# Moving one gather tile per block pair from the Pool queue's indirect DMA to register-addressed row DMAs on the sync queue

A Trainium2 kernel in raw Bass, reviewed for correctness before it was run.

## The reference

~~~python
import numpy as np
import jax
import jax.numpy as jnp
def _softmax(x, axis=-1):
    return jax.nn.softmax(x, axis=axis)
def _gelu(x):
    return jax.nn.gelu(x, approximate=True)
def _silu(x):
    return jax.nn.silu(x)
def _sigmoid(x):
    return jax.nn.sigmoid(x)
def _layernorm(x, axis=-1, eps=1e-05):
    m = jnp.mean(x, axis=axis, keepdims=True)
    v = jnp.var(x, axis=axis, keepdims=True)
    return (x - m) / jnp.sqrt(v + eps)
def _scatter_add(tgt, idx, src, axis=0):
    return tgt.at[idx].add(src)
def _segment_sum(src, seg, n):
    return jax.ops.segment_sum(src, seg, n)
kernel_name = 'mk_gnn_preln_d2_gnn_r8_53c5c5'
def setup_inputs(seed: int=0):
    np.random.seed(seed)
    _w = jnp.asarray
    def _rec_inputs():
        import jax
        import jax.numpy as jnp
        _gk = jax.random.key(seed)
        x = -0.000202 + 1 * jax.random.normal(jax.random.fold_in(_gk, 1), (12500, 64), jnp.float32)
        _s = jax.random.randint(jax.random.fold_in(_gk, 2), (200000,), 0, 12500, jnp.int32)
        _d = jax.random.randint(jax.random.fold_in(_gk, 3), (200000,), 0, 12500, jnp.int32)
        _loop = jnp.arange(12500, dtype=jnp.int32)
        src = jnp.concatenate([_s, _d, _loop])
        dst = jnp.concatenate([_d, _s, _loop])
        _o = jnp.argsort(dst, stable=True)
        src = src[_o]
        dst = dst[_o]
        edge_type_65 = jax.random.randint(jax.random.fold_in(_gk, 13), (412500,), 0, 65, jnp.int32)
        return (x, src, dst, edge_type_65)
    x, src, dst, edge_type_65 = _rec_inputs()
    def _L0_gnn_setup():
        import jax, jax.numpy as jnp
        import numpy as np
        N_SRC = 12500
        N_DST = 12500
        N_EDGES = 200000
        D = 64
        key = jax.random.key(seed)
        k1, k2, k3 = jax.random.split(key, 3)
        src_emb = jax.random.normal(k1, (N_SRC, D), dtype=jnp.float32)
        edge_src = jax.random.randint(k2, (N_EDGES,), 0, N_SRC, dtype=jnp.int64)
        edge_dst = jax.random.randint(k3, (N_EDGES,), 0, N_DST, dtype=jnp.int64)
        return {'src_emb': src_emb, 'edge_src': edge_src, 'edge_dst': edge_dst, 'n_dst': N_DST}
    _L0_gnn_all = _L0_gnn_setup()
    _L0_gnn_in = {k: v for k, v in _L0_gnn_all.items() if k in ()}
    del _L0_gnn_all
    def _L1_gnn_setup():
        import jax, jax.numpy as jnp
        import numpy as np
        N, E, D, R, L = (6250, 75000, 64, 65, 2)
        def _rgcn_conv(x, src, dst, edge_type, W_r, W_root, b):
            n, d = x.shape
            r = W_r.shape[0]
            seg = dst * r + edge_type
            msg = x[src]
            agg = jax.ops.segment_sum(msg, seg, num_segments=n * r).reshape(n, r, d)
            cnt = jax.ops.segment_sum(jnp.ones((msg.shape[0],), x.dtype), seg, num_segments=n * r).reshape(n, r, 1)
            mean = agg / jnp.maximum(cnt, 1.0)
            out = jnp.einsum('nrd,rdk->nk', mean, W_r)
            return out + x @ W_root + b
        key = jax.random.key(seed)
        ks = jax.random.split(key, 10)
        x = jax.random.normal(ks[0], (N, D), dtype=jnp.float32)
        edge_index = jax.random.randint(ks[1], (2, E), 0, N, dtype=jnp.int64)
        edge_type = jax.random.randint(ks[2], (E,), 0, R, dtype=jnp.int64)
        s = 1.0 / np.sqrt(D)
        W = jax.random.normal(ks[3], (L, R, D, D), dtype=jnp.float32) * s
        root = jax.random.normal(ks[4], (L, D, D), dtype=jnp.float32) * s
        bias = jax.random.normal(ks[5], (L, D), dtype=jnp.float32) * 0.01
        res_W = jax.random.normal(ks[6], (L, D, D), dtype=jnp.float32) * s
        res_b = jax.random.normal(ks[7], (L, D), dtype=jnp.float32) * 0.01
        return {'x': x, 'edge_index': edge_index, 'edge_type': edge_type, 'W': W, 'root': root, 'bias': bias, 'res_W': res_W, 'res_b': res_b}
    _L1_gnn_all = _L1_gnn_setup()
    _L1_gnn_in = {k: v for k, v in _L1_gnn_all.items() if k in ('W', 'root', 'bias', 'res_W', 'res_b')}
    del _L1_gnn_all
    return {'x': x, 'src': src, 'dst': dst, 'edge_type_65': edge_type_65, 'L1_gnn_W': _L1_gnn_in['W'], 'L1_gnn_root': _L1_gnn_in['root'], 'L1_gnn_bias': _L1_gnn_in['bias'], 'L1_gnn_res_W': _L1_gnn_in['res_W'], 'L1_gnn_res_b': _L1_gnn_in['res_b']}
def reference(x, src, dst, edge_type_65, L1_gnn_W, L1_gnn_root, L1_gnn_bias, L1_gnn_res_W, L1_gnn_res_b):
    import jax
    import jax.numpy as jnp
    def _L0_gnn_ref(src_emb, edge_src, edge_dst, n_dst):
        import jax, jax.numpy as jnp
        import numpy as np
        N_SRC = 12500
        N_DST = 12500
        N_EDGES = 200000
        D = 64
        n_src = src_emb.shape[0]
        ones = jnp.ones(edge_src.shape[0], dtype=src_emb.dtype)
        out_deg = jax.ops.segment_sum(ones, edge_src, num_segments=n_src)
        in_deg = jax.ops.segment_sum(ones, edge_dst, num_segments=n_dst)
        src_norm = jnp.clip(out_deg, 1.0) ** (-0.5)
        dst_norm = jnp.clip(in_deg, 1.0) ** (-0.5)
        h_src = src_emb * src_norm[:, None]
        msgs = h_src[edge_src]
        agg = jax.ops.segment_sum(msgs, edge_dst, num_segments=n_dst)
        return agg * dst_norm[:, None]
    def _L1_gnn_ref(x, edge_index, edge_type, W, root, bias, res_W, res_b):
        import jax, jax.numpy as jnp
        import numpy as np
        N, E, D, R, L = (6250, 75000, 64, 65, 2)
        def _rgcn_conv(x, src, dst, edge_type, W_r, W_root, b):
            n, d = x.shape
            r = W_r.shape[0]
            seg = dst * r + edge_type
            msg = x[src]
            agg = jax.ops.segment_sum(msg, seg, num_segments=n * r).reshape(n, r, d)
            cnt = jax.ops.segment_sum(jnp.ones((msg.shape[0],), x.dtype), seg, num_segments=n * r).reshape(n, r, 1)
            mean = agg / jnp.maximum(cnt, 1.0)
            out = jnp.einsum('nrd,rdk->nk', mean, W_r)
            return out + x @ W_root + b
        src, dst = (edge_index[0], edge_index[1])
        h = x
        for l in range(W.shape[0]):
            conv = _rgcn_conv(h, src, dst, edge_type, W[l], root[l], bias[l])
            conv = jax.nn.relu(conv)
            res = jax.nn.relu(h @ res_W[l] + res_b[l])
            h = conv + res
        return h
    edge_index = jnp.stack([src, dst])
    h = jnp.maximum(_layernorm(x, axis=-1), 0.0)
    x = x + _L0_gnn_ref(h, src, dst, 12500)
    h = jnp.maximum(_layernorm(x, axis=-1), 0.0)
    x = x + _L1_gnn_ref(h, edge_index, edge_type_65, L1_gnn_W, L1_gnn_root, L1_gnn_bias, L1_gnn_res_W, L1_gnn_res_b)
    return x
_drawn_inputs = setup_inputs
def setup_inputs(seed=0):
    import zlib
    import numpy as np
    out = dict(_drawn_inputs(seed))
    spreads = {}
    factors = {'L1_gnn_bias': 8.0, 'L1_gnn_res_b': 23.448}
    for name, (base, spread) in spreads.items():
        noise = np.random.default_rng([zlib.crc32(name.encode()), seed]).standard_normal(out[name].shape)
        drawn = base * np.exp(spread * noise) if base else spread * noise
        out[name] = jnp.asarray(drawn.astype(out[name].dtype))
    for name, factor in factors.items():
        out[name] = (out[name] * factor).astype(out[name].dtype)
    return out
~~~

## The kernel before

This version passed the check below.

Parts that the change does not touch are left out, as marked.

~~~python
import concourse.bass as bass
from concourse import mybir
from contextlib import ExitStack
P = 128
class Chain:
    def __init__(self, eng, sem):
        self.eng, self.sem, self.n, self.base = eng, sem, 0, 0
    def __call__(self, ins, wait_alone=None):
        self.n += 1
        ins.then_inc(self.sem, 1)
        if wait_alone:
            wait_alone(self.eng, self.sem, self.base + self.n)
        else:
            self.eng.wait_ge(self.sem, self.base + self.n)
    def enter(self, i, per):
        self.before, self.per = self.n, per
        self.base, self.n = i * per + self.before, 0
    def leave(self, rounds):
        assert self.n == self.per, (self.n, self.per)
        self.base, self.n = 0, self.before + rounds * self.per
def column_of(t, T):
    return (2 * t + 1) * P // (2 * T)
def gnn_kernel(nc, N, E, R, D, x, src, dst, etype, W, root, bias, res_W, res_b,
               tile_base, iota_row, part_col, ident_in, step_diff, out):
    f32, bf16, i32 = mybir.dt.float32, mybir.dt.bfloat16, mybir.dt.int32
    ALU, ACT, AX = mybir.AluOpType, mybir.ActivationFunctionType, mybir.AxisListType
    NB = -(-N // P)
    S = NB
    NBK = S + 2
    OFF = P + P // 2
    T = -(-E // (P * S))
    J = 3
    K = T // J
    SIGNS = 4
    ET = S * T
    FULL = E // P
    REST = E - FULL * P
    CH = -(-(ET + T) // P)
    ETP = CH * P
    RUN = P + 1
    RX = R + 2
    YW = RX * D
    BANK = 512
    YC = -(-YW // BANK)
    SG = 3
    YG = -(-YC // SG)
    EPS = 1e-5
    KR = K + 2
    assert T == J * K and S % 2 == 0 and NBK * P * RX < 1 << 24
    ctx = ExitStack()
    with ctx:
        def sb(name, shape, dt):
            return ctx.enter_context(nc.sbuf_tensor(name, shape, dt))
        def pb(name):
            return ctx.enter_context(nc.psum_tensor(name, [P, BANK], f32))
        def sem(name):
            return ctx.enter_context(nc.semaphore(name))
        h0_table = nc.dram_tensor("h0_table", [NBK * P, D], f32, kind="Internal").ap()
        y_table = [nc.dram_tensor(f"y_table{l}", [NBK * P * RX, D], f32, kind="Internal").ap()
                   for l in range(2)]
        key_row = nc.dram_tensor("key_row", [1 + ETP, P], f32, kind="Internal").ap()
        dump = nc.dram_tensor("dump", [P, 2, 16], f32, kind="Internal").ap()
        y_rows = [t.rearrange("(n r) d -> n (r d)", r=RX) for t in y_table]
        x_sb = sb("x_sb", [P, NBK, D], f32)
        src_i = sb("src_i", [P, ETP], i32)
        pair_i = sb("pair_i", [P, ETP], i32)
        dst_rel = sb("dst_rel", [P, ETP], f32)
        key_col = sb("key_col", [P, ETP], f32)
        w_sb = sb("w_sb", [P, ETP], f32)
        scr = sb("scr", [P, max(2 * ETP, NBK * (D + 1), J * KR * P)], f32)
        rows = sb("rows", [P, J, K, D + 1], f32)
        onehot = sb("onehot", [P, 2, K, P], f32)
        w_raw = sb("w_raw", [P, YW], f32)
        ystage = sb("ystage", [P, 2, SG * BANK], f32)
        w_parts = sb("w_parts", [P, 3, YW], bf16)
        agg_t = sb("agg_t", [P, 2, 2 * P], f32)
        brow = sb("brow", [1, 3 * D], f32)
        ones = sb("ones", [1, P], f32)
        idx_st = sb("idx_st", [P, J, K], i32)
        iota = sb("iota", [P, 2 * P], bf16)
        iota_f = sb("iota_f", [P, 2 * P], f32)
# ... lines 82 to 103 left out
        def flat(t):
            return t[:, :, :].rearrange("p a b -> p (a b)") if len(t.shape) == 3 \
                else t[:, :, :, :].rearrange("p a b c -> p (a b c)")
        w_scr = flat(w_parts).bitcast(f32)
        raw = {"src": w_scr[:, 0:ETP].bitcast(i32), "type": w_sb[:, :].bitcast(i32),
               "dst": scr[:, 0:ETP].bitcast(i32),
               "next": pair_i[:, :], "run": key_col[:, :].bitcast(i32)}
        f_src, f_pair, f_dst = w_scr[:, 0:ETP], w_sb[:, :], scr[:, 0:ETP]
        f_rel, f_key = scr[:, ETP:2 * ETP], w_raw[:, 0:ETP]
        f_next, f_run = pair_i[:, :].bitcast(f32), key_col[:, :]
        in_win = flat(rows)[:, 0:ETP // 2].bitcast(bf16)
        ordered = flat(onehot)[:, 0:ETP // 2].bitcast(bf16)
        src_lo = key_col[:, 0:ET].bitcast(bf16).rearrange("p (t b) -> p t b", b=2)
        src_hi = pair_i[:, 0:ET].bitcast(bf16).rearrange("p (t b) -> p t b", b=2)
        src_bits = dst_rel[:, :].bitcast(i32)
        lo_half = w_scr[:, ETP:ETP + ET // K * SIGNS]
        signs_sb = flat(rows)[:, ETP // 2:ETP // 2 + NBK]
        diff = flat(rows)[:, ETP // 2 + P:ETP // 2 + 2 * P]
        hist_oh = flat(ystage).bitcast(bf16)[:, 0:4 * K * P].rearrange("p (a k n) -> p a k n", a=2, k=K)
        xc = scr[:, 0:NBK * D].rearrange("p (b d) -> p b d", d=D)
        HB = (NBK + 1) // 2
        sq = w_scr[:, 0:HB * D].rearrange("p (b d) -> p b d", d=D)
        same = w_raw[:, :].bitcast(bf16)[:, 0:K * 3 * P].rearrange("p (k n) -> p k n", k=K)
        key_b = scr[:, 0:J * KR * P].rearrange("p (j n) -> p j n", j=J)
        g_at = [0]
        def g_buf(n):
# ... lines 130 to 135 left out
        TILES = FULL + (1 if REST else 0)
        BEYOND = 1 << 23
        FAR = 1 << 22
        sums_table = [None] + [nc.dram_tensor(f"sums_table{l}", [NBK * P, D + 1], f32, kind="Internal").ap()
                               for l in range(3)]
        pair_table = nc.dram_tensor("pair_table", [NB * P * R, 1], f32, kind="Internal").ap()
        sums_ps = [pb(f"sums_ps{i}") for i in range(2)]
        y_ps = [pb(f"y_ps{i}") for i in range(2)]
        t_ps = ctx.enter_context(nc.psum_tensor("t_ps", [P, 2 * BANK], bf16))
# ... lines 145 to 180 left out
        pool_step = sem("pool_step")
        rows_centred = sem("rows_centred")
        sq_in = sem("sq_in")
        sq_out = sem("sq_out")
        h0_ready = sem("h0_ready")
        h0_saved = sem("h0_saved")
        w_loaded = [sem(f"w_loaded{l}") for l in range(2)]
        w_ready = [sem(f"w_ready{l}") for l in range(2)]
        passed = sem("passed")
        out_saved = sem("out_saved")
        gathered = [[sem(f"gathered{l}{j}") for j in range(J)] for l in range(3)]
        idx_staged = [sem(f"idx_staged{l}") for l in range(3)]
        onehot_ready = [sem(f"onehot_ready{l}") for l in range(3)]
        agg_done = [sem(f"agg_done{l}") for l in range(3)]
        sums_read = [sem(f"sums_read{l}") for l in range(3)]
        block_done = [sem(f"block_done{l}") for l in range(3)]
        block_read = [sem(f"block_read{l}") for l in range(3)]
        h_ready = [sem(f"h_ready{l}") for l in range(3)]
        hT_done = [sem(f"hT_done{l}") for l in range(2)]
        hT_ready = [sem(f"hT_ready{l}") for l in range(2)]
        y_done = [sem(f"y_done{l}") for l in range(2)]
        y_read = [sem(f"y_read{l}") for l in range(2)]
        y_saved = [[sem(f"y_saved{l}{k}") for k in range(2)] for l in range(2)]
        rr_loaded = [[sem(f"rr_loaded{l}{k}") for k in range(2)] for l in range(3)]
        key_loaded = [sem(f"key_loaded{j}") for j in range(J)]
        key_used = sem("key_used")
        block = ctx.enter_context(nc.Block())
        N_CONST = 5
        HEAD = P - OFF % P
        XF = (N - HEAD) // P
        XR = N - HEAD - XF * P
        EVAC = 4
        TG = -(-CH // EVAC)
        assert 0 < XR and XF + 3 == NBK
        def y_cols(c):
            return min(BANK, YW - c * BANK)
        def group_cols(g):
            return min(SG * BANK, YW - g * SG * BANK)
        Y_AFTER = ((), (0, 1), range(2, YG))
        def wait_alone(eng, sem, value):
# ... lines 221 to 223 left out
        def _(sp):
# ... lines 225 to 234 left out
            for to, of in ((iota_f, iota_row), (pcol, part_col), (tbase, tile_base), (ident, ident_in),
                           (diff, step_diff)):
                sp.dma_start(to if to is diff else to[:, :], of).then_inc(loaded["consts"], 16)
            sp.wait_ge(fill, 7)
            for name, of, ahead in (("src", src, 0), ("dst", dst, 0), ("type", etype, 0), ("next", dst, 1),
# ... lines 240 to 244 left out
                r0 = full - c0 * P
                sp.dma_start(v[:, 0:c0, :], of[ahead:ahead + c0 * P * P].rearrange("(c p e) -> p c e", p=P, e=P))\
                  .then_inc(loaded[name], 16)
                sp.dma_start(v[0:r0, c0, :], of[ahead + c0 * P * P:ahead + full * P].rearrange("(p e) -> p e", e=P))\
                  .then_inc(loaded[name], 16)
                sp.dma_start(v[r0:r0 + 1, c0, 0:rest], of[ahead + full * P:E].rearrange("(p e) -> p e", p=1))\
                  .then_inc(loaded[name], 16)
            sp.dma_start(x_sb[:, 2:XF + 2, :], x[HEAD:HEAD + XF * P, :].rearrange("(b p) d -> p b d", p=P))\
              .then_inc(loaded["x"], 16)
            sp.dma_start(x_sb[P - HEAD:P, 1, :], x[0:HEAD, :]).then_inc(loaded["x"], 16)
            sp.dma_start(x_sb[0:XR, XF + 2, :], x[HEAD + XF * P:N, :]).then_inc(loaded["x"], 16)
            load_biases(0)
            sp.wait_ge(f_ready["key"], 1)
            sp.dma_start(key_row[1:1 + ETP, :].rearrange("(c p) e -> p c e", p=P),
                         f_key.rearrange("p (c e) -> p c e", e=P)).then_inc(key_saved, 16)
            sp.dma_start(key_row[0:1, :], f_key[P - 1:P, ETP - P:ETP]).then_inc(key_saved, 16)
            sp.wait_ge(h0_ready, 1)
            sp.dma_start(h0_table.rearrange("(b p) d -> p b d", p=P), xc).then_inc(h0_saved, 16)
            sp.wait_ge(tr_done, 3 * TG)
            sp.wait_ge(key_saved, 32)
            load_weights(0)
            def load_keys(m, j):
                of = key_row[m * K:m * K + KR, :] if isinstance(m, int) else key_row[bass.ds(m * K, KR), :]
                sp.dma_start(key_b[:, j, :], of.rearrange("k e -> (k e)").partition_broadcast(P))\
                  .then_inc(key_loaded[j], 16)
            def load_rr(l, s, par):
                sp.dma_start(rr[:, par, :], y_rows[l - 1][bass.ds(s * P, P), R * D:YW])\
                  .then_inc(rr_loaded[l][par], 16)
            def save_y(l, s, u, parts=range(YG)):
                for g in parts:
                    slot = (YG * u + g) % 2
                    wait_alone(sp, y_read[l], s * YC + min(g * SG + SG, YC) + 1)
                    sp.dma_start(y_rows[l][bass.ds(s * P, P), g * SG * BANK:g * SG * BANK + group_cols(g)],
                                 ystage[:, slot, 0:group_cols(g)]).then_inc(y_saved[l][slot], 16)
            def all_y_saved(l):
                n = YG * NBK
                for slot in range(2):
                    sp.wait_ge(y_saved[l][slot], 16 * ((n + 1 - slot) // 2 + 1))
            sp.wait_ge(flag_ready, 1)
            in_windows = sp.value_load(flag[0:1, 0:1], min_val=0, max_val=1)
            with sp.If(in_windows == 1):
                for l in range(3):
                    if l < 2:
                        for slot in range(2):
                            sp.dma_start(dump[:, slot, :], ystage[:, slot, 0:16]).then_inc(y_saved[l][slot], 16)
                    if l >= 1:
                        all_y_saved(l - 1)
                        if l == 1:
                            load_biases(1)
                        sp.dma_start(rr[:, 0, :], y_rows[l - 1][0:P, R * D:YW]).then_inc(rr_loaded[l][0], 16)
                    if l == 0:
                        sp.wait_ge(h0_saved, 16)
                        sp.wait_ge(key_saved, 32)
                        for j in range(J):
                            load_keys(j, j)
                    with sp.Fori(0, S // 2) as i:
                        for u in range(2):
                            s = i * 2 + u
                            def next_keys(j):
                                sp.wait_ge(key_used, s * J + j + 1)
                                load_keys(s * J + J + j, j)
                            if l == 0:
                                next_keys(0)
                                next_keys(1)
                            if l >= 1:
                                sp.wait_ge(h_ready[l], s + 1)
                                load_rr(l, s + 1, 1 - u)
                            if l < 2:
                                save_y(l, s, u, range(YG - 1))
                            if l == 0:
                                next_keys(2)
                            if l < 2:
                                save_y(l, s, u, (YG - 1,))
                    if l >= 1:
                        sp.wait_ge(h_ready[l], S + 1)
                        load_rr(l, S + 1, (S + 1) % 2)
                    else:
                        sp.wait_ge(key_used, S * J)
                        load_weights(1)
                    if l < 2:
                        for s in (S, S + 1):
                            save_y(l, s, s % 2)
            with sp.Else():
                for kind in range(4):
                    table = sums_table[kind].rearrange("(b p) c -> p b c", p=P) if kind else \
                        pair_table.rearrange("(p n) c -> p (n c)", p=P)
                    n = table.shape[1]
                    zero = scr[:, 0:NB * R] if not kind else \
                        scr[:, 0:n * (D + 1)].rearrange("p (b c) -> p b c", c=D + 1)
                    sp.wait_ge(zeros_ready, 1)
                    sp.dma_start(table, zero).then_inc(sums_zeroed, 16)
                for kind in range(4):
                    def load_edges(t, rows_n):
# ... lines 338 to 392 left out
        def _(pool):
            c0 = FULL // P * P
            for name, value in (("src", NBK * P - OFF), ("dst", -1), ("type", -1), ("next", 1 << 20),
                                ("run", 1 << 20)):
                pool.memset(raw[name][:, (c0 - P if name == "run" else c0):ETP], value).then_inc(fill, 1)
            for b0, b1 in ((0, 2), (XF + 2, NBK)):
                pool.memset(x_sb[:, b0:b1, :].rearrange("p b d -> p (b d)"), 0.0).then_inc(fill, 1)
# ... lines 400 to 407 left out
            G = nc.gpsimd
# ... lines 409 to 413 left out
            pool.wait_ge(ordered_ready, 1)
            G.tensor_tensor(in_win, in_win, ordered, ALU.mult).then_inc(win_ready, 1)
            def fold(of, to, scratch):
                w = D // 2
                while w:
                    p_step(G.tensor_tensor(scratch[:, :, 0:w] if w > 1 else to.unsqueeze(2),
                                           of[:, :, 0:w], of[:, :, w:2 * w], ALU.add))
                    of, w = scratch, w // 2
            pool.wait_ge(fill, 15)
            pool.wait_ge(loaded["x"], 48)
            pool.wait_ge(tr_done, 2 * TG)
            pool.wait_ge(f_ready["pair"], 1)
            pool.wait_ge(win_ready, 1)
            block_halves = [(b0, min(b0 + HB, NBK)) for b0 in range(0, NBK, HB)]
            for b0, b1 in block_halves:
                fold(x_sb[:, b0:b1, :], nrm[:, 2, b0:b1], sq[:, 0:b1 - b0, :])
            p_step(G.tensor_scalar(nrm[:, 2, :], nrm[:, 2, :], 1.0 / D, None, ALU.mult))
            p_step(G.tensor_tensor(xc, x_sb[:, :, :], nrm[:, 2, :].unsqueeze(2).to_broadcast([P, NBK, D]),
                                   ALU.subtract))
            for b0, b1 in block_halves:
                p_step(G.tensor_tensor(sq[:, 0:b1 - b0, :], xc[:, b0:b1, :], xc[:, b0:b1, :], ALU.mult))
                fold(sq[:, 0:b1 - b0, :], nrm[:, 0, b0:b1], sq[:, 0:b1 - b0, :])
            p_step(G.tensor_scalar(nrm[:, 0, :], nrm[:, 0, :], 1.0 / D, None, ALU.mult))
            pool.sem_inc(sq_in, 1)
            G.tensor_scalar(xc, xc, 0.0, None, ALU.max).then_inc(rows_centred, 1)
            pool.wait_ge(win_summed, 1)
            pool.memset(flat(rows), 1.0).then_inc(rows_centred, 1)
            pool.wait_ge(rows_centred, 2)
            pool.wait_ge(flag_ready, 1)
            in_windows = pool.value_load(flag[0:1, 0:1], min_val=0, max_val=1)
            with pool.If(in_windows == 1):
                for l in range(3):
                    table = h0_table if l == 0 else y_table[l - 1]
                    if l == 0:
                        pool.wait_ge(h0_saved, 16)
                    else:
                        n = YG * NBK
                        for slot in range(2):
                            pool.wait_ge(y_saved[l - 1][slot], 16 * ((n + 1 - slot) // 2 + 1))
                    with pool.Fori(0, S) as s:
                        for j in range(J):
                            q = s * J + j
                            wait_alone(pool, idx_staged[l], q + 1)
                            wait_alone(pool, agg_done[l], q + 1)
                            for k in range(K):
                                pool.indirect_dma_start(
                                    out=rows[:, j, k, 0:D], out_offset=None, in_=table,
                                    in_offset=bass.IndirectOffsetOnAxis(ap=idx_st[:, j, k:k + 1], axis=0))\
                                    .then_inc(gathered[l][j], 16)
            with pool.Else():
                for kind in range(4):
                    sums, top = (pair_table, NB * P * R - 1) if kind == 0 else (sums_table[kind], NBK * P - 1)
                    def gather(to, table, idx, top=None):
                        more = {} if top is None else {"bounds_check": top, "oob_is_err": False}
                        pool.indirect_dma_start(out=to, out_offset=None, in_=table,
                                                in_offset=bass.IndirectOffsetOnAxis(ap=idx, axis=0), **more)\
                            .then_inc(g_gathered[kind], 16)
                    def add_tile(t):
                        wait_alone(pool, g_eq_ready[kind], t + 1)
                        gather(g_old[:, 0:sums.shape[1]], sums, g_idx[:, 0:1], top)
                        if kind >= 1:
                            gather(g_rows[:, 0:D], h0_table if kind == 1 else y_table[kind - 2], g_idx[:, 1:2])
# ... lines 476 to 488 left out
                    if kind == 1:
                        pool.wait_ge(h0_saved, 16)
                    if kind >= 2:
                        for slot in range(2):
# ... lines 493 to 498 left out
        def _(act):
# ... lines 500 to 502 left out
            def turn(a, to):
                for g in range(TG):
                    n = a * TG + g
                    c0, c1 = g * EVAC * P, min(g * EVAC + EVAC, CH) * P
                    act.wait_ge(tr_done, n + 1)
                    nc.scalar.activation(to[:, c0:c1], y_ps[n % 2][:, 0:c1 - c0], ACT.Copy)\
                      .then_inc(tr_read, 1)
# ... lines 510 to 513 left out
            with act.Fori(0, ET // K // 2) as i:
                for v in range(2):
                    q = i * 2 + v
                    act.wait_ge(hist_done, q + 1)
                    for a in range(SIGNS):
                        ins = nc.scalar.activation(hist_oh[:, v, K - SIGNS + a, 0:P], iota[:, 0:P], ACT.Sign,
                                                   bias=lo_half[:, bass.ds(q * SIGNS + a, 1)], scale=-1.0)
                    ins.then_inc(signs_ready, 1)
            act.wait_ge(hist_done, ET // K + 4)
            turn(2, key_col)
# ... lines 524 to 526 left out
            def stage(l, s, j):
                q0 = s * T + j * K
                idx = pair_i if l else src_i
                of = idx[:, j * K:(j + 1) * K] if isinstance(s, int) else idx[:, bass.ds(q0, K)]
                nc.scalar.activation(idx_st[:, j, :], of, ACT.Copy).then_inc(idx_staged[l], 1)
            def read_sums(l, s, par):
                act.wait_ge(agg_done[l], s * J + J)
                act.wait_ge(block_done[l], s + 1)
                nc.scalar.activation(agg_t[0:D + 1, par, :], sums_ps[par][0:D + 1, 0:2 * P], ACT.Copy)\
# ... lines 536 to 551 left out
            with act.If(in_windows == 1):
                for l in range(3):
                    act.wait_ge(agg_done[l], J)
                    for j in range(J):
                        stage(l, 0, j)
# ... lines 557 to 559 left out
                    with act.Fori(0, S // 2) as i:
                        for u in range(2):
                            s = i * 2 + u
                            read_sums(l, s, 1 - u)
                            act.wait_ge(agg_done[l], s * J + 1 + J)
                            stage(l, s + 1, 0)
                            if l == 0:
                                root_of(s * 2 + 3, col[:, 1:2], col[:, 0:1])
                                root_of(s * 2 + 4, col[:, 2:3], mv[:, 1:2], bias=eps[:, :])
                            for j in range(1, J):
                                act.wait_ge(agg_done[l], s * J + j + 1 + J)
                                stage(l, s + 1, j)
                                if l < 2:
# ... lines 573 to 594 left out
        def _(pe):
            pe.wait_ge(loaded["consts"], 16 * N_CONST)
            pe.wait_ge(fill, 15)
            pe.wait_ge(ident_ready, 1)
            def turn(a, name, of):
                pe.wait_ge(f_ready[name], 1)
                for g in range(TG):
# ... lines 602 to 605 left out
                    else:
                        pe.wait_ge(tr_read, n - TG - 1)
                    for c in range(g * EVAC, min(g * EVAC + EVAC, CH)):
                        ins = nc.tensor.transpose(y_ps[n % 2][:, (c % EVAC) * P:(c % EVAC + 1) * P],
                                                  of[:, c * P:(c + 1) * P], ident[:, :])
                    ins.then_inc(tr_done, 1)
            turn(0, "src", f_src)
            turn(1, "rel", f_rel)
# ... lines 614 to 616 left out
            with pe.Fori(0, ET // K // 2) as i:
                for v in range(2):
                    pe.wait_ge(hist_ready, i * 2 + v + 1)
                    for k in range(K):
# ... lines 621 to 623 left out
                        ins = nc.tensor.matmul(ps[:, 0:NBK], hist_oh[:, v, k, 0:P],
                                               hist_oh[:, v, k, P:P + NBK], start=False, stop=False)
                    ins.then_inc(hist_done, 1)
            nc.tensor.matmul(signs_ps[:, 0:NBK], zeros[:, 0:P], zeros[:, 0:NBK], start=False, stop=True)\
              .then_inc(hist_done, 1)
            pe.wait_ge(signs_read, 1)
            nc.tensor.matmul(deg_ps[:, 0:NBK], diff, signs_sb, start=False, stop=True).then_inc(hist_done, 1)
            turn(2, "key", f_key)
            turn(3, "pair", f_pair)
            pe.wait_ge(win_ready, 1)
            for c in range(CH):
                ins = nc.tensor.matmul(block_ps[0:1, 0:P], ones_col[:, :], in_win[:, c * P:(c + 1) * P],
                                       start=c == 0, stop=c == CH - 1)
            ins.then_inc(win_summed, 1)
            def transform(l, s, parts=range(YG)):
                if 0 in parts:
                    pe.wait_ge(h_ready[l], s + 1 + 1)
                    for a in range(2):
                        ins = nc.tensor.transpose(t_ps[:, a * P:(a + 1) * P],
                                                  h_parts[:, a, :, :].rearrange("p b d -> p (b d)"), ident_b[:, :])
                    ins.then_inc(hT_done[l], 1)
                    pe.wait_ge(hT_ready[l], s + 1)
                for c in [c for g in parts for c in range(g * SG, min(g * SG + SG, YC))]:
# ... lines 647 to 653 left out
                    if lastc:
                        o = R * D - c * BANK
                        ins = nc.tensor.matmul(y_ps[c % 2][:, o:o + 2 * D], ones[:, :], brow[:, D:3 * D],
                                               start=False, stop=True)
                    ins.then_inc(y_done[l], 1)
            def clear_sums(par, width, start=True, stop=False):
                return nc.tensor.matmul(sums_ps[par][0:width, 0:2 * P], zeros_b[:, 0:width], zeros_b[:, 0:2 * P],
                                        start=start, stop=stop)
            def turn_block(l, s, par, first=True):
# ... lines 663 to 666 left out
                for n, (b, o) in enumerate(halves):
                    ins = nc.tensor.matmul(block_ps[:, 0:width], agg_t[0:width, b, o:o + P], ident[0:width, 0:width],
                                           start=n == 0, stop=n == len(halves) - 1)
                ins.then_inc(block_done[l], 1)
            pe.wait_ge(flag_ready, 1)
            in_windows = pe.value_load(flag[0:1, 0:1], min_val=0, max_val=1)
            with pe.If(in_windows == 1):
                for l in range(3):
                    width = D + 1 if l == 0 else D
                    clear_sums(1, D + 1, stop=True).then_inc(agg_done[l], J)
                    nc.tensor.transpose(t_ps[:, 0:P], ident_b[:, :], ident_b[:, :]).then_inc(block_done[l], 1)
                    if l < 2:
                        nc.tensor.transpose(t_ps[:, 0:P], ident_b[:, :], ident_b[:, :]).then_inc(hT_done[l], 1)
                        pe.wait_ge(w_ready[l], 1)
                    with pe.Fori(0, S // 2) as i:
                        for u in range(2):
                            s = i * 2 + u
                            for j in range(J):
                                q = s * J + j
                                if j == 0:
                                    pe.wait_ge(sums_read[l], s + 1)
                                    clear_sums(u, D + 1)
                                if l < 2 and j:
                                    transform(l, s, Y_AFTER[j - 1][1:])
                                pe.wait_ge(onehot_ready[l], q + 1)
                                pe.wait_ge(gathered[l][j], (s + 1) * 16 * K)
                                for k in range(K):
                                    c = column_of(j * K + k, T)
                                    ins = nc.tensor.matmul(sums_ps[u][0:width, c:c + P], rows[:, j, k, 0:width],
                                                           onehot[:, (J * u + j) % 2, k, :], start=False, stop=False)
                                if j == J - 1:
                                    ins = clear_sums(u, D + 1, start=False, stop=True)
                                ins.then_inc(agg_done[l], 1)
                                if j == 0:
                                    turn_block(l, s, u)
                                if l < 2:
                                    transform(l, s, Y_AFTER[j][0:1])
                    turn_block(l, S, 0)
# ... lines 705 to 709 left out
            with pe.Else():
                for kind in range(4):
# ... lines 712 to 725 left out
                    if l in (0, 1):
                        pe.wait_ge(w_ready[l], 1)
                        nc.tensor.transpose(t_ps[:, 0:P], ident_b[:, :], ident_b[:, :]).then_inc(hT_done[l], 1)
                        with pe.Fori(0, S // 2) as i:
                            for u in range(2):
# ... lines 731 to 734 left out
        def _(dve):
            V = nc.vector
# ... lines 737 to 740 left out
            dve.wait_ge(loaded["src"], 48)
            V.tensor_scalar(f_src, raw["src"], float(OFF), None, ALU.add).then_inc(f_ready["src"], 1)
            dve.wait_ge(loaded["dst"], 48)
            step(V.tensor_copy(f_dst, raw["dst"]))
# ... lines 745 to 747 left out
            for g in range(TG):
                c0, c1 = g * EVAC * P, min(g * EVAC + EVAC, CH) * P
                dve.wait_ge(tr_done, g + 1)
                V.tensor_copy(src_i[:, c0:c1], y_ps[g % 2][:, 0:c1 - c0]).then_inc(src_read, 1)
            dve.wait_ge(loaded["next"], 48)
# ... lines 753 to 758 left out
            dve.wait_ge(ordered_ready, 1)
            dve.wait_ge(src_read, TG)
            step(V.tensor_single_scalar(src_bits, src_i[:, :], P - 1, ALU.bitwise_and))
            step(V.tensor_copy(src_lo, src_bits[:, 0:ET].unsqueeze(2).to_broadcast([P, ET, 2])))
# ... lines 763 to 765 left out
            step(V.tensor_single_scalar(src_bits, src_i[:, :], 7, ALU.arith_shift_right))
            step(V.tensor_copy(src_hi, src_bits[:, 0:ET].unsqueeze(2).to_broadcast([P, ET, 2])))
            step(V.tensor_scalar_min(src_i[:, :], src_i[:, :], float(NBK * P - 1)))
            V.tensor_copy(col[:, 0:1], eps[:, :]).then_inc(halves_ready, 1)
            dve.wait_ge(loaded["type"], 48)
            step(V.tensor_copy(f_pair, raw["type"]))
            V.scalar_tensor_tensor(f_key, f_dst, float(R), f_pair, ALU.mult, ALU.add).then_inc(f_ready["key"], 1)
            dve.wait_ge(f_ready["key"], 1)
            dve.wait_ge(tr_done, TG)
            step(V.tensor_scalar(f_src, f_src, float(NBK * P - 1), float(RX), ALU.min, ALU.mult))
            V.tensor_tensor(f_pair, f_src, f_pair, ALU.add).then_inc(f_ready["pair"], 1)
            dve.wait_ge(f_ready["pair"], 1)
            dve.wait_ge(fill, 15)
            with dve.Fori(0, ET // K // 2) as i:
                for v in range(2):
                    q = i * 2 + v
                    dve.wait_ge(hist_done, q + 1)
                    for of, c0, c1, k in ((src_lo, 0, P, K - SIGNS), (src_hi, P, P + NBK, K)):
                        n = (c1 - c0) // 2
                        ins = V.tensor_tensor(
                            hist_oh[:, v, 0:k, c0:c1].rearrange("p k (n b) -> p k n b", b=2),
                            iota[:, 0:2 * n].rearrange("p (n b) -> p n b", b=2).unsqueeze(1).to_broadcast([P, k, n, 2]),
                            of[:, bass.ds(q * K, k), :].unsqueeze(2).to_broadcast([P, k, n, 2]), ALU.is_equal)
                    ins.then_inc(hist_ready, 1)
            dve.wait_ge(hist_done, ET // K + 3)
            V.tensor_copy(signs_sb, signs_ps[:, 0:NBK]).then_inc(signs_read, 1)
            dve.wait_ge(hist_done, ET // K + 4)
            dve.wait_ge(rows_centred, 1)
            V.tensor_scalar_max(nrm[:, 1, :], deg_ps[:, 0:NBK], 1.0).then_inc(sq_in, 1)
            dve.wait_ge(sq_out, 2)
# ... lines 796 to 800 left out
            step(V.tensor_reduce(win_cnt[:, :], block_ps[0:1, 0:P], AX.X, ALU.add))
            V.tensor_scalar(flag[:, :], win_cnt[:, :], float(E), None, ALU.is_equal).then_inc(flag_ready, 1)
            dve.wait_ge(tr_read, 3 * TG)
            def make_onehot(l, q, u, j):
                dve.wait_ge(agg_done[l], q + 2)
                for k in range(K):
                    at = bass.ds(q * K + k, 1)
# ... lines 808 to 810 left out
                    else:
                        ins = V.tensor_scalar(to, iota[:, 0:P], dst_rel[:, at], w_sb[:, at], ALU.is_equal, ALU.mult)
                ins.then_inc(onehot_ready[l], 1)
            def weigh(q, j, s):
                dve.wait_ge(key_loaded[j], s * 16 + 16)
                for k in range(K):
                    ins = V.tensor_scalar(same[:, k, :], key_b[:, j, k * P:(k + 3) * P],
                                          key_col[:, bass.ds(q * K + k, 1)], None, ALU.is_equal, ALU.add,
                                          accum_out=edge_cnt[:, k:k + 1])
                ins.then_inc(key_used, 1)
                dve.wait_ge(key_used, q + 1)
                step(V.reciprocal(w_sb[:, bass.ds(q * K, K)], edge_cnt[:, :]))
# ... lines 823 to 860 left out
            def finish_block(l, s, stored=False):
# ... lines 862 to 866 left out
                else:
                    ps = block_ps
                    dve.wait_ge(block_done[l], s + 2)
                dve.wait_ge(rr_loaded[l][par], ((s - par) // 2 if at is not None else s_half[0]) * 16 + 16)
                step(V.tensor_scalar_max(rr[:, par, D:2 * D], rr[:, par, D:2 * D], 0.0))
                V.tensor_tensor(agg[:, :], ps[:, 0:D], rr[:, par, 0:D], ALU.add).then_inc(block_read[l], 1)
# ... lines 873 to 907 left out
            with dve.Else():
                step.n, step.base = n_before, 0
                dve.wait_ge(h0_saved, 16)
                V.memset(scr[:, :], 0.0).then_inc(zeros_ready, 1)
                dve.wait_ge(zeros_ready, 1)
                g_chain = Chain(dve, g_step)
# ... lines 914 to 976 left out
_NAMES = ["x", "src", "dst", "edge_type_65", "L1_gnn_W", "L1_gnn_root", "L1_gnn_bias", "L1_gnn_res_W",
          "L1_gnn_res_b"]
def layout(N, E):
# ... lines 980 to 985 left out
    return {
        "tile_base": np.ascontiguousarray(base.reshape(ch, P).T.astype(np.float32)),
        "iota_row": np.tile(np.arange(2 * P, dtype=np.float32), (P, 1)),
# ... lines 989 to 992 left out
def kernel(**inputs):
# ... lines 994 to 999 left out
    N, D = inputs["x"].shape
    E = inputs["src"].shape[0]
    for name, a in [(n, inputs[n]) for n in _NAMES] + list(layout(N, E).items()):
        a = _np.ascontiguousarray(a)
        arrays[f"in_{name}"] = a
        args.append(nc.dram_tensor(f"in_{name}", a.shape, _mybir.dt.from_np(a.dtype), kind="ExternalInput").ap())
    args.append(nc.dram_tensor("out_0", (N, D), _mybir.dt.float32, kind="ExternalOutput").ap())
# ... lines 1007 to 1010 left out
~~~

## The change

The Pool queue issues every indirect gather in the three message-passing layers. This version takes the last tile of each pair of blocks off that queue. The clamped source indices and the pair indices are also stored in DRAM as `idx_row`. The sync engine reads 128 of them per pair into registers, 32 at a time, and fetches each row with a plain DMA into a new buffer, `rows_sp`. Pool's loop and the PE waits are recounted for the smaller number of gathers, and the last matmul of the pair takes `rows_sp` as its stationary operand.

~~~diff
--- before.py
+++ after.py
@@ -58,8 +58,9 @@
         h0_table = nc.dram_tensor("h0_table", [NBK * P, D], f32, kind="Internal").ap()
         y_table = [nc.dram_tensor(f"y_table{l}", [NBK * P * RX, D], f32, kind="Internal").ap()
                    for l in range(2)]
         key_row = nc.dram_tensor("key_row", [1 + ETP, P], f32, kind="Internal").ap()
+        idx_row = [nc.dram_tensor(f"idx_row{k}", [ETP, P], i32, kind="Internal").ap() for k in range(2)]
         dump = nc.dram_tensor("dump", [P, 2, 16], f32, kind="Internal").ap()
         y_rows = [t.rearrange("(n r) d -> n (r d)", r=RX) for t in y_table]
         x_sb = sb("x_sb", [P, NBK, D], f32)
         src_i = sb("src_i", [P, ETP], i32)
@@ -68,8 +69,9 @@
         key_col = sb("key_col", [P, ETP], f32)
         w_sb = sb("w_sb", [P, ETP], f32)
         scr = sb("scr", [P, max(2 * ETP, NBK * (D + 1), J * KR * P)], f32)
         rows = sb("rows", [P, J, K, D + 1], f32)
+        rows_sp = sb("rows_sp", [P, D + 1], f32)
         onehot = sb("onehot", [P, 2, K, P], f32)
         w_raw = sb("w_raw", [P, YW], f32)
         ystage = sb("ystage", [P, 2, SG * BANK], f32)
         w_parts = sb("w_parts", [P, 3, YW], bf16)
@@ -112,8 +114,9 @@
         f_rel, f_key = scr[:, ETP:2 * ETP], w_raw[:, 0:ETP]
         f_next, f_run = pair_i[:, :].bitcast(f32), key_col[:, :]
         in_win = flat(rows)[:, 0:ETP // 2].bitcast(bf16)
         ordered = flat(onehot)[:, 0:ETP // 2].bitcast(bf16)
+        i_row = [scr[:, ETP:2 * ETP].bitcast(i32), scr[:, 0:ETP].bitcast(i32)]
         src_lo = key_col[:, 0:ET].bitcast(bf16).rearrange("p (t b) -> p t b", b=2)
         src_hi = pair_i[:, 0:ET].bitcast(bf16).rearrange("p (t b) -> p t b", b=2)
         src_bits = dst_rel[:, :].bitcast(i32)
         lo_half = w_scr[:, ETP:ETP + ET // K * SIGNS]
@@ -187,8 +190,11 @@
         w_loaded = [sem(f"w_loaded{l}") for l in range(2)]
         w_ready = [sem(f"w_ready{l}") for l in range(2)]
         passed = sem("passed")
         out_saved = sem("out_saved")
+        idx_ready = [sem(f"idx_ready{k}") for k in range(2)]
+        idx_saved = sem("idx_saved")
+        row_loaded = [[sem(f"row_loaded{l}{n}") for n in range(4)] for l in range(3)]
         gathered = [[sem(f"gathered{l}{j}") for j in range(J)] for l in range(3)]
         idx_staged = [sem(f"idx_staged{l}") for l in range(3)]
         onehot_ready = [sem(f"onehot_ready{l}") for l in range(3)]
         agg_done = [sem(f"agg_done{l}") for l in range(3)]
@@ -205,8 +211,9 @@
         key_loaded = [sem(f"key_loaded{j}") for j in range(J)]
         key_used = sem("key_used")
         block = ctx.enter_context(nc.Block())
         N_CONST = 5
+        PART = 32
         HEAD = P - OFF % P
         XF = (N - HEAD) // P
         XR = N - HEAD - XF * P
         EVAC = 4
@@ -257,8 +264,12 @@
             sp.wait_ge(f_ready["key"], 1)
             sp.dma_start(key_row[1:1 + ETP, :].rearrange("(c p) e -> p c e", p=P),
                          f_key.rearrange("p (c e) -> p c e", e=P)).then_inc(key_saved, 16)
             sp.dma_start(key_row[0:1, :], f_key[P - 1:P, ETP - P:ETP]).then_inc(key_saved, 16)
+            for k in range(2):
+                sp.wait_ge(idx_ready[k], 1)
+                sp.dma_start(idx_row[k].rearrange("(c p) e -> p c e", p=P),
+                             i_row[k].rearrange("p (c e) -> p c e", e=P)).then_inc(idx_saved, 16)
             sp.wait_ge(h0_ready, 1)
             sp.dma_start(h0_table.rearrange("(b p) d -> p b d", p=P), xc).then_inc(h0_saved, 16)
             sp.wait_ge(tr_done, 3 * TG)
             sp.wait_ge(key_saved, 32)
@@ -279,8 +290,18 @@
             def all_y_saved(l):
                 n = YG * NBK
                 for slot in range(2):
                     sp.wait_ge(y_saved[l][slot], 16 * ((n + 1 - slot) // 2 + 1))
+            row_regs = [sp.alloc_register(f"row{n}") for n in range(PART)]
+            def load_rows(l, i, part):
+                table = h0_table if l == 0 else y_table[l - 1]
+                tile_of = (i * 2 + 1) * T + T - 1
+                sp.load(row_regs, idx_row[min(l, 1)][bass.ds(tile_of, 1), part * PART:(part + 1) * PART])
+                for n, reg in enumerate(row_regs):
+                    e = part * PART + n
+                    at = sp.snap(reg, min_val=0, max_val=table.shape[0] - 1)
+                    sp.dma_start(rows_sp[e:e + 1, 0:D], table[bass.ds(at, 1), :])\
+                      .then_inc(row_loaded[l][part], 16)
             sp.wait_ge(flag_ready, 1)
             in_windows = sp.value_load(flag[0:1, 0:1], min_val=0, max_val=1)
             with sp.If(in_windows == 1):
                 for l in range(3):
@@ -296,11 +317,17 @@
                         sp.wait_ge(h0_saved, 16)
                         sp.wait_ge(key_saved, 32)
                         for j in range(J):
                             load_keys(j, j)
+                    if l >= 1:
+                        all_y_saved(l - 1)
+                    sp.wait_ge(h0_saved, 16)
+                    sp.wait_ge(idx_saved, 32)
                     with sp.Fori(0, S // 2) as i:
+                        sp.wait_ge(agg_done[l], i * 2 * J + J)
                         for u in range(2):
                             s = i * 2 + u
+                            load_rows(l, i, 2 * u)
                             def next_keys(j):
                                 sp.wait_ge(key_used, s * J + j + 1)
                                 load_keys(s * J + J + j, j)
                             if l == 0:
@@ -310,8 +337,9 @@
                                 sp.wait_ge(h_ready[l], s + 1)
                                 load_rr(l, s + 1, 1 - u)
                             if l < 2:
                                 save_y(l, s, u, range(YG - 1))
+                            load_rows(l, i, 2 * u + 1)
                             if l == 0:
                                 next_keys(2)
                             if l < 2:
                                 save_y(l, s, u, (YG - 1,))
@@ -427,8 +455,9 @@
             block_halves = [(b0, min(b0 + HB, NBK)) for b0 in range(0, NBK, HB)]
             for b0, b1 in block_halves:
                 fold(x_sb[:, b0:b1, :], nrm[:, 2, b0:b1], sq[:, 0:b1 - b0, :])
             p_step(G.tensor_scalar(nrm[:, 2, :], nrm[:, 2, :], 1.0 / D, None, ALU.mult))
+            pool.wait_ge(idx_saved, 32)
             p_step(G.tensor_tensor(xc, x_sb[:, :, :], nrm[:, 2, :].unsqueeze(2).to_broadcast([P, NBK, D]),
                                    ALU.subtract))
             for b0, b1 in block_halves:
                 p_step(G.tensor_tensor(sq[:, 0:b1 - b0, :], xc[:, b0:b1, :], xc[:, b0:b1, :], ALU.mult))
@@ -436,10 +465,11 @@
             p_step(G.tensor_scalar(nrm[:, 0, :], nrm[:, 0, :], 1.0 / D, None, ALU.mult))
             pool.sem_inc(sq_in, 1)
             G.tensor_scalar(xc, xc, 0.0, None, ALU.max).then_inc(rows_centred, 1)
             pool.wait_ge(win_summed, 1)
+            pool.memset(rows_sp[:, :], 1.0).then_inc(rows_centred, 1)
             pool.memset(flat(rows), 1.0).then_inc(rows_centred, 1)
-            pool.wait_ge(rows_centred, 2)
+            pool.wait_ge(rows_centred, 3)
             pool.wait_ge(flag_ready, 1)
             in_windows = pool.value_load(flag[0:1, 0:1], min_val=0, max_val=1)
             with pool.If(in_windows == 1):
                 for l in range(3):
@@ -449,14 +479,14 @@
                     else:
                         n = YG * NBK
                         for slot in range(2):
                             pool.wait_ge(y_saved[l - 1][slot], 16 * ((n + 1 - slot) // 2 + 1))
-                    with pool.Fori(0, S) as s:
-                        for j in range(J):
-                            q = s * J + j
+                    with pool.Fori(0, S // 2) as i:
+                        for u, j in [(u, j) for u in range(2) for j in range(J)]:
+                            q = i * 2 * J + u * J + j
                             wait_alone(pool, idx_staged[l], q + 1)
                             wait_alone(pool, agg_done[l], q + 1)
-                            for k in range(K):
+                            for k in range(K - 1 if (u, j) == (1, J - 1) else K):
                                 pool.indirect_dma_start(
                                     out=rows[:, j, k, 0:D], out_offset=None, in_=table,
                                     in_offset=bass.IndirectOffsetOnAxis(ap=idx_st[:, j, k:k + 1], axis=0))\
                                     .then_inc(gathered[l][j], 16)
@@ -688,12 +718,19 @@
                                     clear_sums(u, D + 1)
                                 if l < 2 and j:
                                     transform(l, s, Y_AFTER[j - 1][1:])
                                 pe.wait_ge(onehot_ready[l], q + 1)
-                                pe.wait_ge(gathered[l][j], (s + 1) * 16 * K)
+                                if j < J - 1:
+                                    pe.wait_ge(gathered[l][j], (s + 1) * 16 * K)
+                                else:
+                                    pe.wait_ge(gathered[l][j], i * (16 * (2 * K - 1)) + 16 * (K + u * (K - 1)))
+                                if (u, j) == (1, J - 1):
+                                    for part in range(4):
+                                        pe.wait_ge(row_loaded[l][part], (i + 1) * 16 * PART)
                                 for k in range(K):
                                     c = column_of(j * K + k, T)
-                                    ins = nc.tensor.matmul(sums_ps[u][0:width, c:c + P], rows[:, j, k, 0:width],
+                                    of = rows_sp[:, 0:width] if (u, j, k) == (1, J - 1, K - 1) else rows[:, j, k, 0:width]
+                                    ins = nc.tensor.matmul(sums_ps[u][0:width, c:c + P], of,
                                                            onehot[:, (J * u + j) % 2, k, :], start=False, stop=False)
                                 if j == J - 1:
                                     ins = clear_sums(u, D + 1, start=False, stop=True)
                                 ins.then_inc(agg_done[l], 1)
@@ -771,11 +808,15 @@
             step(V.tensor_copy(f_pair, raw["type"]))
             V.scalar_tensor_tensor(f_key, f_dst, float(R), f_pair, ALU.mult, ALU.add).then_inc(f_ready["key"], 1)
             dve.wait_ge(f_ready["key"], 1)
             dve.wait_ge(tr_done, TG)
+            dve.wait_ge(tr_done, 2 * TG)
+            dve.wait_ge(win_ready, 1)
+            V.tensor_scalar_min(i_row[0], f_src, float(NBK * P - 1)).then_inc(idx_ready[0], 1)
             step(V.tensor_scalar(f_src, f_src, float(NBK * P - 1), float(RX), ALU.min, ALU.mult))
             V.tensor_tensor(f_pair, f_src, f_pair, ALU.add).then_inc(f_ready["pair"], 1)
             dve.wait_ge(f_ready["pair"], 1)
+            V.tensor_copy(i_row[1], f_pair).then_inc(idx_ready[1], 1)
             dve.wait_ge(fill, 15)
             with dve.Fori(0, ET // K // 2) as i:
                 for v in range(2):
                     q = i * 2 + v
~~~

## The check

The check is the build for the chip, then a run in the instruction-level simulator with its race detector on. The run must end, and the outputs must be finite and agree with the reference within bounds. The ways it can end:

A. it passes
B. a data race: two accesses to the same memory (SBUF, PSUM or DRAM) that nothing orders, a PSUM bank conflict among them
C. a semaphore race: a wait that different increments can meet, or an increment or clear that is not ordered with a wait and can change what the wait sees
D. deadlock or hang: instructions wait on each other for ever, whether the build finds the cycle, the simulator stops, or the run times out
E. NaN or inf turns up in an output or on the way
F. wrong values: finite, but they differ from the reference by more than the check allows
G. a read of memory that was never written or still holds another tile's data, or an access out of bounds
H. the build refuses the kernel: no space, an operand or instruction that the hardware rules do not allow, or a check of the builder such as low-precision accumulation
I. the chip stops the program with an error

## The review, before the run

Sizes: S=98, T=33, J=3, K=11, ETP=3328, TG=7, NBK=100, RX=67.

**Indices.** `f_src[p, c*128+e]` holds edge e of tile c*128+p. The `(c p) e -> p c e` store therefore gives `idx_row[tile, e]`. `tile_of` is at most 97*33+32 = 3233, below 3328. Row 0 is clamped to 12799. Pair values stay below 12800*67, so both `snap` bounds hold. Safe.

**Reuse of scr.** `i_row[0]` lies over `f_rel`. The added `tr_done, 2 * TG` and `win_ready` waits cover the visible transpose and window uses. `i_row[1]` lies over `f_dst`, whose last visible DVE reader is covered by `f_ready["key"]`. Pool overwrites both with `xc` only after `pool.wait_ge(idx_saved, 32)`, the full count of two DMAs. Safe.

**f_src.** `V.tensor_scalar_min(i_row[0], f_src, ...)` is followed by an in-place rewrite of `f_src` with no wait on `idx_ready[0]`. This is a write after a read on one engine; it is probably accepted here. The surrounding code does wait on its own semaphores in similar places.

**Counts.**
- For j=2, Pool issues 11 + 10 gathers per pair. PE waits for `i*336 + 16*(11 + 10u)`, which matches.
- Each `row_loaded` part gains 32*16 = 512 per trip, and PE waits for `(i+1)*512`, at most 25088. PE waits for the full sum, and the next trip's DMAs are held back by `agg_done`. Safe.

**Reuse of rows_sp between trips.** `sp.wait_ge(agg_done[l], i * 2 * J + J)` is the initial J plus all matmuls of earlier pairs. The previous reader is finished, across layers too.

**Deadlock.** Part 3 is issued before `save_y` of group 2, whose transform follows the last matmul. Groups 0 and 1 are transformed before that matmul. Keys and `rr` for the next block were requested one block earlier. The DVE's new waits need Pool's `win_ready` and the second transpose, which appear to need nothing later from DVE. No cycle found.

**DRAM sources.** `h0_saved`, `idx_saved` and `all_y_saved(l - 1)` precede the row loads. Safe.

**First write of rows_sp.** This is the place that deserves the least trust. Pool runs `pool.memset(rows_sp[:, :], 1.0).then_inc(rows_centred, 1)` over all 65 columns. SP then writes columns 0:64 of the same buffer by DMA. The order between the two must reach SP.

The only visible wait that covers the memset is Pool's own `pool.wait_ge(rows_centred, 3)`. That was enough for `rows`, because Pool also issues the gathers that fill `rows`. For `rows_sp` the second writer is another queue.

SP's first `load_rows(0, 0, 0)` has these waits in front of it:
- `h0_saved`, which goes back to DVE's `rows_centred, 1`. That is the relu on `xc`, which comes before the memset.
- `key_saved` and `idx_saved`, which come from DVE data and SP's own DMAs.
- `flag_ready`, which comes from DVE after PE's window sum. Pool's memset also waits on `win_summed`, but as a sibling branch.
- `agg_done[0] >= 3`, which is PE's opening `clear_sums` and does not wait on Pool's memset.

None of these descends from the memset, so memset and row DMA are two unordered writes. In time the memset should land well before, since the `h0_table` store sits between. Values would then look right, but a detector that follows semaphores should report it. A late memset would replace fetched features with 1.0.

PE's read of the ones column is safe: it waits on `gathered`, which follows Pool's wait for 3. PE's order does not help SP, which writes before it.

**Build.** There are 32 SP registers plus a `snap` per row in 12 unrolled calls, 15 more semaphores, and 260 bytes per partition. Register pressure is the main build risk.

Chances: A 11%, B 67%, C 3%, D 4%, E 1%, F 2%, G 2%, H 9%, I 1%.

Forecast: B

## The result

The version failed with a data race.

~~~text
RaceCondition: Single-core race (core 0)
WRITE(rows_sp) without proper synchronization with prior op WRITE(rows_sp) which is Pool instruction #55, but this WRITE is only synchronized with Pool instructions through #54. The current op is SDMA packets on HWDGE queue of SP (qSPDynamicHW) engines 0 (#40 on engine 0).
Prior Instruction I-3785 :  PL Memset wait:S[win_summed]>=1 out=[dt.float32@rows_sp_set:[[65, 128], [1, 65]]] mode=Const constant=1065353216  update:S[rows_centred]++1
Current Instruction I-149 :  SP DMACopy out=[dt.float32@rows_sp_set:[[65, 1], [1, 64]], R64[SP_bcreg0_lo:SP_bcreg0_hi]] in=[dt.float32@h0_table_set:R[SP_tmp_147][[64, 1], [1, 64]], R64[SP_bcreg0_lo:SP_bcreg0_hi]] queue=qSPDynamicHW mode=Copy oob_is_err=True cce_op=AluOpType.bypass single_packet=False ant_dge_precooked=True  update:S[row_loaded00]+=16
~~~

## The repair

A later version passed the same check. Against the failing version:

~~~diff
--- before.py
+++ after.py
@@ -316,20 +316,21 @@
                     if l == 0:
                         sp.wait_ge(h0_saved, 16)
                         sp.wait_ge(key_saved, 32)
                         for j in range(J):
                             load_keys(j, j)
                     if l >= 1:
                         all_y_saved(l - 1)
                     sp.wait_ge(h0_saved, 16)
                     sp.wait_ge(idx_saved, 32)
+                    wait_alone(sp, rows_centred, 3)
                     with sp.Fori(0, S // 2) as i:
-                        sp.wait_ge(agg_done[l], i * 2 * J + J)
+                        wait_alone(sp, agg_done[l], i * 2 * J + J)
                         for u in range(2):
                             s = i * 2 + u
                             load_rows(l, i, 2 * u)
                             def next_keys(j):
                                 sp.wait_ge(key_used, s * J + j + 1)
                                 load_keys(s * J + J + j, j)
                             if l == 0:
                                 next_keys(0)
                                 next_keys(1)
~~~

## Why

**The fault.** `rows_sp` has two writers on two queues, and no wait joins their first writes. Pool fills the whole buffer:

`pool.memset(rows_sp[:, :], 1.0).then_inc(rows_centred, 1)`

SP then writes single rows of it by DMA:

`sp.dma_start(rows_sp[e:e + 1, 0:D], table[bass.ds(at, 1), :])`

The two overlap in columns 0 to 63. The memset's only announcement is its increment of `rows_centred`. The wait that covers it is `pool.wait_ge(rows_centred, 3)`, which directly holds back Pool alone. No printed SP wait names that semaphore.

The older buffer `rows` did not need such a wait on another queue. Its memset and the indirect gathers that refill it are both issued by Pool, the gathers after Pool's own wait. The change gave the new buffer the same memset and the same wait, but moved the second write to SP.

**How the message comes about.** The tool's current instruction has output `[[65, 1], [1, 64]]` and `update:S[row_loaded00]+=16`. That is one row in layer 0, part 0. The prior instruction is the Pool memset with `wait:S[win_summed]>=1`.

Ahead of that DMA, SP has waited on `key_saved`, `idx_saved`, `flag_ready`, `h0_saved` and `agg_done[0]` at 3. The opening 3 comes from `clear_sums(1, D + 1, stop=True).then_inc(agg_done[l], J)`, which needs nothing from the memset. `flag_ready` follows PE's window sum, which the memset also waits for, so they are siblings.

`h0_saved` reaches back to Pool through DVE's `dve.wait_ge(rows_centred, 1)`. That value is first given by the relu on `xc`, the Pool instruction just before the memset in code. This fits the report that the write is ordered "through #54" while the memset is #55. The Pool instructions cannot all be counted, because some lines are left out.

**How far it reaches.** From the second trip on, `agg_done[0] >= 9` means that PE has finished a pair. PE waited there on `gathered`, which Pool issues after its wait for 3, so the memset is ordered. Part 1 of the first trip comes after `save_y`, which waits for `y_read`. If `y_read` follows PE's transforms, as its name suggests, only the 32 rows of the first part were exposed.

**The repair.** `wait_alone(sp, rows_centred, 3)` before the `Fori` removes the fault. The printed code increments `rows_centred` three times: the relu, the `rows_sp` memset and the `rows` memset. A value of 3 therefore cannot be reached before the `rows_sp` memset has completed. The value 1 is given by the relu, and the value 2 would name the `rows_sp` memset only through the order in which Pool's instructions complete. This is a real ordering edge, not a silenced check. It runs in all three layers, but only the first needs it.

The other changed line turns `sp.wait_ge(agg_done[l], i * 2 * J + J)` into `wait_alone(sp, agg_done[l], i * 2 * J + J)`. Semaphore and value are the same, so nothing printed shows that this change adds an order with the memset.

**Not settled.** The body of `wait_alone` is left out and the two changes were run together. The evidence does not show whether the second is needed beside the first, or whether a plain `sp.wait_ge(rows_centred, 3)` would do (not run).

## On a chip

The code leaves a real hazard on a chip: the engines run independently, and a late memset would replace fetched features in `rows_sp` with 1.0, giving finite wrong values. The expected timing favours the memset, since SP must first wait for the `h0_table` store of about 3.3 MB, which itself follows the relu just ahead of the memset in Pool's order. This rests on the code and on the Trainium skill's overview page, which says that the engines synchronise only through semaphores; no chip run is shown.

## The review in hindsight

The review was right, and the deciding step was to list the main waits in front of `load_rows(0, 0, 0)` and trace each of those back to its source. It found that `h0_saved` reaches only the relu, "which comes before the memset", and that matches the tool's "through #54". It also saw why `rows` had been safe: "Pool also issues the gathers that fill `rows`".

One gap is that it did not say how far the race reaches. The wait `agg_done[l], i * 2 * J + J` orders every later trip through `gathered`, so the exposure is confined to the first trip.

Its two lesser doubts did not come first. The build accepted the registers and the `snap` calls, since the run reached the simulator. The in-place rewrite of `f_src` stands unchanged in the version that passed.

## What to carry to other kernels

When a buffer's refill moves from one queue to another, look again at its initialisation: a wait that sufficed while one engine did both may not order the new writer. For the first write from the new queue, list each wait before it and follow it back to see whether it descends from the memset's completion. An ancestor of the memset, or a sibling that shares its trigger, is not enough. When the semaphore has several sources, wait for a count that cannot be reached without the increment that is meant.
